# A change to a kernel

A Trainium2 kernel in Tile. Each change is traced through the code before it is run; then its result is given, and at the end why.

## The inputs

The reference program's inputs, by name, type and shape:

~~~text
L0_attn_a_x: float32 [2, 2048, 256]
L0_attn_a_gamma: float32 [256]
L0_attn_a_w_qkva: float32 [768, 256]
L0_attn_b_W_q: float32 [256, 1024]
L0_attn_b_W_k: float32 [256, 1024]
L0_attn_b_W_v: float32 [256, 1024]
L0_attn_b_W_o: float32 [1024, 256]
L0_ffn_W1: float32 [1024, 256]
L0_ffn_b1: float32 [1024]
L0_ffn_W2: float32 [256, 1024]
L0_ffn_b2: float32 [256]
~~~

## The kernel

This version passes the check below.

~~~python
from contextlib import ExitStack
import concourse.bass as bass
import concourse.tile as tile
from concourse import mybir
from concourse.masks import make_identity, make_upper_triangular
from concourse._compat import with_exitstack
FP = mybir.dt.float32
AF = mybir.ActivationFunctionType
ALU = mybir.AluOpType
AX = mybir.AxisListType
P = 128
B, T, D = 2, 2048, 256
ND = D // P
FF = 4 * D
NF = FF // P
H, DK = 16, 64
NPR = H * DK // P
NCH = B * T // P
CPB = T // P
BC = 4
BT = BC * P
NBLK = T // BT
CH = 64
SQ = 32
NQ = P // SQ
HF, HB, HD, HK = NF // 2, BT // 2, D // 2, H * DK // 2
LN_EPS = 1e-5
RMS_EPS = 1e-12
@with_exitstack
def kernel_body(
    ctx: ExitStack,
    tc: tile.TileContext,
    x: bass.AP,
    gamma: bass.AP,
    wqkva_t: bass.AP,
    w_q: bass.AP,
    w_k: bass.AP,
    w_v: bass.AP,
    w_o: bass.AP,
    w1_t: bass.AP,
    b1: bass.AP,
    w2_t: bass.AP,
    b2: bass.AP,
    out: bass.AP,
):
    nc = tc.nc
    xf = x.rearrange("b t d -> (b t) d")
    of = out.rearrange("b t d -> (b t) d")
    const = ctx.enter_context(tc.tile_pool(name="const", bufs=1))
    psum_pool = ctx.enter_context(tc.tile_pool(name="psum", bufs=1, space=bass.MemoryType.PSUM))
    rings = {"ps": list(range(8))}
    def bank(shape, name, tag="ps"):
        ring = rings[tag]
        ring.append(ring.pop(0))
        return psum_pool.tile(shape, FP, tag=f"bank{ring[-1]}", bufs=1, name=name)
    def three_rings():
        order = rings["ps"]
        rings.update(ps=order[:4], uT=order[4:6], oT=order[6:])
    x_sb = const.tile([P, NCH, D], FP, name="x_sb")
    b1_sb = const.tile([P, NF], FP, name="b1_sb")
    b2_sb = const.tile([P, D], FP, name="b2_sb")
    wq = const.tile([P, ND, H * DK], FP, tag="wq", name="wq")
    wk = const.tile([P, ND, H * DK], FP, tag="wk", name="wk")
    wv = const.tile([P, ND, H * DK], FP, tag="wv", name="wv")
    wo = const.tile([P, NPR, D], FP, name="wo")
    ident = const.tile([P, P], FP, name="ident")
    mask2 = const.tile([P, CH], FP, name="mask2")
    mhalf = const.tile([P, BC], FP, name="mhalf")
    wq_t = const.tile([P, 3, HK], FP, tag="wq_t", name="wq_t")
    wk_t = const.tile([P, 3, HK], FP, tag="wk_t", name="wk_t")
    wv_t = const.tile([P, 3, HK], FP, tag="wv_t", name="wv_t")
    norm_pool = ctx.enter_context(tc.tile_pool(name="norm", bufs=2))
    front_ctx = ctx.enter_context(ExitStack())
    early = front_ctx.enter_context(tc.tile_pool(name="early", bufs=1))
    wqkva = early.tile([P, ND, 3 * D], FP, name="wqkva")
    gam = early.tile([P, ND], FP, name="gam")
    w1 = early.tile([P, ND, FF], FP, name="w1")
    w2 = early.tile([P, NF, D], FP, name="w2")
    w1_s = early.tile([P, 3, HF * P], FP, name="w1_s")
    w2_t3 = early.tile([P, 3, HF, HD], FP, name="w2_t3")
    dram = ctx.enter_context(tc.tile_pool(name="dram", bufs=1, space=bass.MemoryType.DRAM))
    blocks = [b * CPB + k * BC for k in range(NBLK) for b in range(B)]
    def rows(ap, g0, n):
        return ap[g0 * P : (g0 + n) * P, :].rearrange("(c p) d -> p c d", p=P)
    for c in range(BC):
        g = blocks[0] + c
        (nc.scalar if c % 2 else nc.sync).dma_start(out=x_sb[:, g, :], in_=xf[g * P : (g + 1) * P, :])
    nc.scalar.dma_start(out=gam, in_=gamma)
    for part in (2, 1, 0):
        cols = slice(part * D, (part + 1) * D)
        nc.sync.dma_start(out=wqkva[:, :, cols], in_=wqkva_t[:, cols].rearrange("(c p) e -> p c e", p=P))
    nc.sync.dma_start(out=x_sb[:, blocks[1] : blocks[1] + BC, :], in_=rows(xf, blocks[1], BC))
    for c in range(ND):
        nc.sync.dma_start(out=w1[:, c, :], in_=w1_t[c * P : (c + 1) * P, :])
    nc.sync.dma_start(out=x_sb[:, blocks[2] : blocks[2] + BC, :], in_=rows(xf, blocks[2], BC))
    nc.sync.dma_start(out=w2, in_=w2_t.rearrange("(c p) e -> p c e", p=P))
    for g0 in blocks[3:]:
        nc.sync.dma_start(out=x_sb[:, g0 : g0 + BC, :], in_=rows(xf, g0, BC))
    for w_sb, w_in in ((wk, w_k), (wq, w_q), (wv, w_v), (wo, w_o)):
        nc.sync.dma_start(out=w_sb, in_=w_in.rearrange("(c p) e -> p c e", p=P))
    make_identity(nc, ident)
    mask = early.tile([P, P], FP, name="mask")
    make_upper_triangular(nc, mask, val=1.0, diag=False)
    nc.gpsimd.affine_select(
        out=mask, in_=mask, compare_op=ALU.not_equal, fill=1.0, base=0,
        pattern=[[-1, P]], channel_multiplier=1,
    )
    for c in range(2):
        r = slice(c * CH, (c + 1) * CH)
        nc.gpsimd.tensor_copy(mask2[r, :], mask[r, r])
    ones = early.tile([P, P], FP, name="ones")
    nc.vector.memset(ones, 1.0)
    nc.gpsimd.memset(mhalf, -0.5)
    nc.gpsimd.dma_start(out=b1_sb, in_=b1)
    nc.gpsimd.dma_start(out=b2_sb, in_=b2.partition_broadcast(P))
    def chunks(g0, n=BC):
        return list(range(g0, g0 + n))
    def norm_stats(pool, cs, rms=False, bias=False, between=None):
        n, g0 = len(cs), cs[0]
        st = pool.tile([P, BC, 6], FP, tag="st", name=f"st{g0}")
        mv = pool.tile([P, BC, 2], FP, tag="mv", name=f"mv{g0}")
        rs = pool.tile([P, BC], FP, tag="rs", name=f"rs{g0}")
        for c, g in enumerate(cs):
            nc.vector.bn_stats(st[:, c, :], x_sb[:, g, :])
            nc.vector.bn_aggr(mv[:, c, :], st[:, c, :])
            if between and c == n // 2 - 1:
                between()
        mean, var = mv[:, :n, 0], mv[:, :n, 1]
        r = rs[:, :n]
        if rms:
            nc.vector.tensor_scalar(r, var, LN_EPS, RMS_EPS * RMS_EPS / D, ALU.add, ALU.mult)
            nc.vector.tensor_tensor(r, r, var, ALU.max)
        else:
            nc.gpsimd.tensor_scalar_add(r, var, LN_EPS)
        nc.gpsimd.tensor_tensor(r, r, mhalf[:, :n], ALU.pow)
        nb = None
        if bias:
            nb = pool.tile([P, BC], FP, tag="nb", name=f"nb{g0}")
            nc.gpsimd.tensor_tensor(nb[:, :n], mean, r, ALU.mult)
            nc.gpsimd.tensor_scalar_mul(nb[:, :n], nb[:, :n], -1.0)
        return mv, rs, nb
    def norm_rows(pool, cs, stats, xn=None, **kw):
        mv, rs, nb = stats
        if xn is None:
            xn = pool.tile([P, len(cs), D], FP, tag="xn", name=f"xn{cs[0]}", **kw)
        for c, g in enumerate(cs):
            if nb is None:
                nc.vector.tensor_scalar(
                    xn[:, c, :], x_sb[:, g, :], mv[:, c, 0:1], rs[:, c : c + 1],
                    ALU.subtract, ALU.mult,
                )
            else:
                nc.scalar.activation(
                    xn[:, c, :], x_sb[:, g, :], AF.Identity,
                    bias=nb[:, c : c + 1], scale=rs[:, c : c + 1],
                )
        return xn
    def norm_turned(pool, cs, xn, rms=False, xnT=None, **kw):
        n, g0 = len(cs), cs[0]
        if xnT is None:
            xnT = pool.tile([P, ND, n * P], FP, tag="xnT", name=f"xnT{g0}", **kw)
        if not rms and ND * n * P <= 512:
            pt = bank([P, ND, n * P], f"pt{g0}")
            for d in range(ND):
                for c in range(n):
                    nc.tensor.transpose(
                        pt[:, d, c * P : (c + 1) * P], xn[:, c, d * P : (d + 1) * P], ident
                    )
            nc.scalar.copy(xnT, pt)
            return xnT
        xn = xn if isinstance(xn, list) else [xn]
        m = n // len(xn)
        for d in range(ND):
            pt = bank([P, n * P], f"pt{g0}_{d}")
            for c in range(n):
                nc.tensor.transpose(
                    pt[:, c * P : (c + 1) * P], xn[c // m][:, c % m, d * P : (d + 1) * P], ident
                )
            if rms:
                nc.scalar.activation(xnT[:, d, :], pt, AF.Copy, scale=gam[:, d : d + 1])
            else:
                nc.scalar.copy(xnT[:, d, :], pt)
        return xnT
    def ternary_sum(pool, w, name, on_vector):
        wf = w.rearrange("p c e -> p (c e)")
        n = wf.shape[1] // D
        part = pool.tile([P, n], FP, tag="part", name=f"part_{name}")
        if on_vector:
            nc.vector.tensor_reduce(
                part, wf.rearrange("p (a e) -> p a e", e=D), AX.X, ALU.add, apply_absolute_value=True
            )
            return part
        for k in range(n):
            size = pool.tile([P, D], FP, tag="abs", name=f"abs_{name}{k}")
            nc.scalar.activation(size, wf[:, k * D : (k + 1) * D], AF.Abs, accum_out=part[:, k : k + 1])
        return part
    def ternary_total(pool, part, name):
        tot = pool.tile([P, 1], FP, tag="tot", name=f"tot_{name}")
        nc.vector.tensor_reduce(tot, part, AX.X, ALU.add)
        return tot
    def ternary_scale(pool, w, tot, name):
        n = w.shape[1] * w.shape[2]
        pm = bank([P, 1], f"pm_{name}")
        nc.tensor.matmul(pm, lhsT=ones, rhs=tot, start=True, stop=True)
        hs = pool.tile([P, 1], FP, tag="hs", name=f"hs_{name}")
        nc.vector.tensor_scalar(hs, pm, 1.0 / (P * n), 1e-8, ALU.mult, ALU.max)
        nc.vector.tensor_scalar_mul(hs, hs, 0.5)
        nhs = pool.tile([P, 1], FP, tag="nhs", name=f"nhs_{name}")
        nc.vector.tensor_scalar_mul(nhs, hs, -1.0)
        return hs, nhs
    def ternary_part(pool, w, scale, part, name):
        hs, nhs = scale
        n = w.shape[1] * w.shape[2] // 4
        wf = w.rearrange("p c e -> p (c e)")[:, part * n : (part + 1) * n]
        t = pool.tile([P, n], FP, tag="t", name=f"t_{name}{part}")
        nc.vector.scalar_tensor_tensor(t, wf, hs, wf, ALU.is_gt, ALU.subtract)
        nc.vector.scalar_tensor_tensor(t, wf, nhs, t, ALU.is_lt, ALU.subtract)
        nc.gpsimd.tensor_tensor(wf, wf, t, ALU.subtract)
    def scan_part(pool, g0, n, xnT, e, last, between=None):
        nt = n * P
        ps = []
        for part in (2, 1, 0):
            pq = bank([P, BT], f"pq{g0}_{e}_{part}")
            col = part * D + e * P
            for d in range(ND):
                nc.tensor.matmul(
                    pq[:, :nt], lhsT=wqkva[:, d, col : col + P], rhs=xnT[:, d, :],
                    start=(d == 0), stop=(d == ND - 1),
                )
            ps.append(pq[:, :nt])
            if part == 2 and between:
                between()
        pa, pkv, pq = ps
        a = pool.tile([P, BT], FP, tag="a", name=f"a{g0}_{e}")
        nc.scalar.activation(a[:, :nt], pa, AF.Sigmoid)
        sc = pool.tile([P, BT], FP, tag="sc", name=f"sc{g0}_{e}")
        nc.vector.tensor_tensor_scan(sc[:, :nt], a[:, :nt], pkv, last.get(e, 0.0), ALU.mult, ALU.add)
        end = pool.tile([P, 1], FP, tag="end", bufs=6, name=f"end{g0}_{e}")
        nc.gpsimd.tensor_copy(end, sc[:, nt - 1 : nt])
        last[e] = end
        y = pool.tile([P, BT], FP, tag="y", name=f"y{g0}_{e}")
        nc.vector.tensor_tensor(y[:, :nt], sc[:, :nt], pq, ALU.mult)
        return y
    def scan_add(g0, n, ys):
        for e, y in enumerate(ys):
            py = bank([P, BC, P], f"py{g0}_{e}")
            for c in range(n):
                nc.tensor.transpose(py[:, c, :], y[:, c * P : (c + 1) * P], ident)
            xs = x_sb[:, g0 : g0 + n, e * P : (e + 1) * P]
            nc.vector.tensor_tensor(xs, xs, py[:, :n, :], ALU.add)
    def ffn_weights_in():
        lo, hi = slice(0, HF * P), slice(HF * P, FF)
        A11, A12, A21, A22 = w1[:, 0, lo], w1[:, 1, lo], w1[:, 0, hi], w1[:, 1, hi]
        S1, S2, S3, S4 = w1_s[:, 0, :], w1_s[:, 1, :], A21, w1_s[:, 2, :]
        nc.gpsimd.tensor_tensor(S1, A21, A22, ALU.add)
        nc.gpsimd.tensor_tensor(S2, S1, A11, ALU.subtract)
        nc.gpsimd.tensor_tensor(S3, A11, A21, ALU.subtract)
        nc.gpsimd.tensor_tensor(S4, A12, S2, ALU.subtract)
    def ffn_weights_out(first):
        lo, hi = slice(0, HF), slice(HF, NF)
        l, r = slice(0, HD), slice(HD, D)
        B11, B12, B21, B22 = w2[:, lo, l], w2[:, lo, r], w2[:, hi, l], w2[:, hi, r]
        T1, T2, T3, T4 = w2_t3[:, 0], w2_t3[:, 1], B12, w2_t3[:, 2]
        if first:
            nc.gpsimd.tensor_tensor(T1, B12, B11, ALU.subtract)
        else:
            nc.gpsimd.tensor_tensor(T2, B22, T1, ALU.subtract)
            nc.gpsimd.tensor_tensor(T3, B22, B12, ALU.subtract)
            nc.gpsimd.tensor_tensor(T4, B21, T2, ALU.subtract)
    kept = {}
    def ffn_weights_away():
        for nm, w in (("w1", w1), ("w1_s", w1_s), ("w2", w2), ("w2_t3", w2_t3)):
            kept[nm] = dram.tile(w.shape, FP, tag=f"d{nm}", name=f"d{nm}")
            nc.sync.dma_start(out=kept[nm], in_=w)
    def ffn_weights_back(nm, tag):
        w = const.tile(kept[nm].shape, FP, tag=tag, name=f"{nm}_back")
        nc.scalar.dma_start(out=w, in_=kept[nm])
        return w
    def weights_kv(w, t):
        l, r = slice(0, HK), slice(HK, H * DK)
        B11, B12, B21, B22 = w[:, 0, l], w[:, 0, r], w[:, 1, l], w[:, 1, r]
        T1, T2, T3, T4 = t[:, 0, :], t[:, 1, :], B12, t[:, 2, :]
        nc.gpsimd.tensor_tensor(T1, B12, B11, ALU.subtract)
        nc.gpsimd.tensor_tensor(T2, B22, T1, ALU.subtract)
        nc.gpsimd.tensor_tensor(T3, B22, B12, ALU.subtract)
        nc.gpsimd.tensor_tensor(T4, B21, T2, ALU.subtract)
    def ffn_rows(pool, g0, xnT, ts=None):
        if ts is None:
            t = pool.tile([P, 4, HB], FP, tag="xT", bufs=1, name=f"xT{g0}")
            ts = [t[:, i, :] for i in range(4)]
        l, r = slice(0, HB), slice(HB, BT)
        B11, B12, B21, B22 = xnT[:, 0, l], xnT[:, 0, r], xnT[:, 1, l], xnT[:, 1, r]
        T1, T2, T3, T4 = ts
        nc.gpsimd.tensor_tensor(T1, B12, B11, ALU.subtract)
        nc.gpsimd.tensor_tensor(T2, B22, T1, ALU.subtract)
        nc.gpsimd.tensor_tensor(T3, B22, B12, ALU.subtract)
        nc.gpsimd.tensor_tensor(T4, B21, T2, ALU.subtract)
        return xnT, ts
    def ffn_in(g0, rhs, hT, tags=("ps", "ps", "ps"), apart=False):
        xnT, (T1, T2, T3, T4) = rhs
        l, r = slice(0, HB), slice(HB, BT)
        lo, hi = slice(0, HF * P), slice(HF * P, FF)
        A11, A12, S3, A22 = w1[:, 0, lo], w1[:, 1, lo], w1[:, 0, hi], w1[:, 1, hi]
        S1, S2, S4 = w1_s[:, 0, :], w1_s[:, 1, :], w1_s[:, 2, :]
        B11, B21, B22 = xnT[:, 0, l], xnT[:, 1, l], xnT[:, 1, r]
        X, Y, Z = {}, {}, {}
        def product(at, a, name, tag, A, Bm):
            new = a not in at
            if new:
                at[a] = bank([P, 2, HB], f"h{name}{g0}_{a}", tag)
            for j in range(2):
                f = 2 * a + j
                nc.tensor.matmul(
                    at[a][:, j, :], lhsT=A[:, f * P : (f + 1) * P], rhs=Bm,
                    start=(new and j == 0), stop=True, skip_group_check=True,
                )
        def C(i, k, a):
            return hT[a + (2 if i == 2 else 0)][:, :, l if k == 1 else r]
        def gelu(i, k, a, src=None):
            for j in range(2):
                f = 2 * a + j + (HF if i == 2 else 0)
                out = C(i, k, a)[:, j, :]
                nc.scalar.activation(
                    out, out if src is None else src[:, j, :], AF.Gelu, bias=b1_sb[:, f : f + 1]
                )
        def p1(a):
            product(X, a, "x", tags[0], A11, B11)
            nc.scalar.copy(C(1, 1, a), X[a])
            if apart:
                nc.vector.tensor_tensor(C(1, 1, a), C(1, 1, a), Y[a], ALU.add)
        def p2(a):
            product(Y, a, "y", tags[1], A12, B21)
            if apart:
                return
            nc.vector.tensor_tensor(C(1, 1, a), C(1, 1, a), Y[a], ALU.add)
            if a == 1:
                gelu(1, 1, 0)
        def p6(a):
            product(X, a, "x", tags[0], S2, T2)
            nc.scalar.copy(C(1, 2, a), X[a])
            if apart:
                gelu(1, 1, a)
            elif a == 0:
                gelu(1, 1, 1)
        def p5(a):
            product(Z, a, "z", tags[2], S1, T1)
            nc.vector.tensor_copy(C(2, 2, a), Z[a])
        def p7(a):
            product(X, a, "x", tags[0], S3, T3)
            nc.vector.tensor_tensor(C(2, 2, a), C(2, 2, a), X[a], ALU.add)
            gelu(2, 2, a)
        def p3(a):
            product(Z, a, "z", tags[2], S4, B22)
            nc.vector.tensor_tensor(C(1, 2, a), C(1, 2, a), Z[a], ALU.add)
            if a == 1 or apart:
                gelu(1, 2, a)
        def p4(a):
            product(X, a, "x", tags[0], A22, T4)
            if a == 0 and not apart:
                gelu(1, 2, a)
            gelu(2, 1, a, X[a])
        if apart:
            order = [(p, a) for a in range(2) for p in (p2, p1, p5, p6, p7, p3, p4)]
        else:
            order = (
                (p1, 0), (p2, 0), (p1, 1), (p2, 1), (p6, 0), (p5, 0), (p6, 1), (p7, 0), (p5, 1), (p7, 1),
                (p3, 0), (p4, 0), (p3, 1), (p4, 1),
            )
        for p, a in order:
            p(a)
            yield
    def ffn_out(sums, g0, hT, store=False, tags=("ps", "ps", "ps")):
        l, r = slice(0, HB), slice(HB, BT)
        A11, A12 = [h[:, :, l] for h in hT[:2]], [h[:, :, l] for h in hT[2:]]
        A21, A22 = [h[:, :, r] for h in hT[:2]], [h[:, :, r] for h in hT[2:]]
        cl, cr = slice(0, HD), slice(HD, D)
        lo, hi = slice(0, HF), slice(HF, NF)
        B11, B21, B22, T3 = w2[:, lo, cl], w2[:, hi, cl], w2[:, hi, cr], w2[:, lo, cr]
        T1, T2, T4 = (w2_t3[:, i] for i in range(3))
        banks = {}
        def combine(out, a, b, op):
            for h in range(2):
                nc.vector.tensor_tensor(out[h], a[h], b[h], op)
        def product(name, tag, A, Bm, i, k):
            new = name not in banks
            if new:
                banks[name] = bank([P, 2, HD], f"o{name}{g0}", tag)
            for c in range(2):
                for f in range(HF):
                    nc.tensor.matmul(
                        banks[name][:, c, :], lhsT=A[f // 2][:, f % 2, c * P : (c + 1) * P], rhs=Bm[:, f, :],
                        start=(new and c == 0 and f == 0), stop=(f == HF - 1), skip_group_check=True,
                    )
            g = g0 + 2 * (i - 1)
            xs = x_sb[:, g : g + 2, cl if k == 1 else cr]
            nc.vector.tensor_tensor(xs, xs, banks[name], ALU.add)
        def room():
            t = next(sums)
            return [t[:, :2, :], t[:, 2:, :]]
        S1, S2 = room(), room()
        combine(S1, A21, A22, ALU.add)
        combine(S2, S1, A11, ALU.subtract)
        yield
        product("x", tags[0], A11, B11, 1, 1)
        S3, S4 = room(), room()
        combine(S3, A11, A21, ALU.subtract)
        combine(S4, A12, S2, ALU.subtract)
        yield
        product("z", tags[2], S1, T1, 2, 2)
        yield
        product("x", tags[0], S2, T2, 1, 2)
        yield
        product("y", tags[1], A12, B21, 1, 1)
        yield
        product("x", tags[0], S3, T3, 2, 2)
        yield
        product("z", tags[2], S4, B22, 1, 2)
        if store:
            nc.sync.dma_start(out=rows(of, g0, 2), in_=x_sb[:, g0 : g0 + 2, :])
        yield
        product("x", tags[0], A22, T4, 2, 1)
        if store:
            nc.sync.dma_start(out=rows(of, g0 + 2, 2), in_=x_sb[:, g0 + 2 : g0 + 4, :])
    def hidden_sums(pool, g0):
        t = pool.tile([P, 4, HF, HB], FP, tag="hS", bufs=1, name=f"hS{g0}")
        return (t[:, i] for i in range(4))
    def ffn_bias(g0):
        xs = x_sb[:, g0 : g0 + BC, :]
        nc.gpsimd.tensor_tensor(xs, xs, b2_sb.unsqueeze(1).to_broadcast([P, BC, D]), ALU.add)
    def hidden(pool, g0):
        t = pool.tile([P, NF, BT], FP, tag="hT", bufs=1, name=f"hT{g0}")
        return [t[:, 2 * i : 2 * i + 2, :] for i in range(NF // 2)]
    def run(steps, n=None):
        for _ in steps if n is None else zip(range(n), steps):
            pass
    def front(scan_pool, ffn_pool, tern_pool, then, later):
        last = [{} for _ in range(B)]
        units = [(blocks[0], 2), (blocks[0] + 2, 2)] + [(g0, BC) for g0 in blocks[1:]]
        st, xn, xnT, ys, fst, fn = {}, {}, {}, {}, {}, {}
        def s_(u, bias=True, between=None):
            g0, n = units[u]
            st[u] = norm_stats(scan_pool, chunks(g0, n), rms=True, bias=bias, between=between)
        def r_(u):
            xn[u] = norm_rows(scan_pool, chunks(*units[u]), st.pop(u))
        def t_(u):
            xnT[u] = norm_turned(scan_pool, chunks(*units[u]), xn.pop(u), rms=True)
        def q_(u, e, between=None):
            g0, n = units[u]
            ys.setdefault(u, []).append(scan_part(scan_pool, g0, n, xnT[u], e, last[g0 // CPB], between))
        def a_(u):
            scan_add(*units[u], ys.pop(u))
        def fs_(i):
            fst[i] = norm_stats(ffn_pool, chunks(blocks[i]), bias=True)
        def fr_(i):
            fn[i] = norm_rows(ffn_pool, chunks(blocks[i]), fst.pop(i), bufs=1)
        def ft_(i):
            fn[i] = norm_turned(ffn_pool, chunks(blocks[i]), fn[i], bufs=1)
        def fw_(i):
            fn[i] = ffn_rows(ffn_pool, blocks[i], fn[i])
        def tern(w, scale, part):
            ternary_part(tern_pool, w, scale, part, "w1" if w is w1 else "w2")
        scales = {}
        def quarters_1():
            scales[1] = ternary_scale(tern_pool, w1, tot1, "w1")
            tern(w1, scales[1], 0)
            tern(w1, scales[1], 1)
        def quarters_2():
            scales[2] = ternary_scale(tern_pool, w2, tot2, "w2")
            tern(w2, scales[2], 0)
        s_(0, bias=False)
        r_(0)
        s_(1, bias=False)
        r_(1)
        t_(0)
        q_(0, 0)
        s_(2)
        t_(1)
        q_(0, 1)
        tot1 = ternary_total(tern_pool, ternary_sum(tern_pool, w1, "w1", True), "w1")
        r_(2)
        q_(1, 0)
        s_(3)
        a_(0)
        t_(2)
        q_(1, 1)
        r_(3)
        q_(2, 0, quarters_1)
        sum2 = ternary_sum(tern_pool, w2, "w2", False)
        s_(4)
        a_(1)
        tern(w1, scales[1], 2)
        t_(3)
        q_(2, 1)
        r_(4)
        tern(w1, scales[1], 3)
        ffn_weights_in()
        tot2 = ternary_total(tern_pool, sum2, "w2")
        q_(3, 0)
        fs_(0)
        a_(2)
        t_(4)
        q_(3, 1, quarters_2)
        fr_(0)
        tern(w2, scales[2], 1)
        q_(4, 0)
        fs_(1)
        a_(3)
        tern(w2, scales[2], 2)
        ft_(0)
        q_(4, 1)
        fw_(0)
        tern(w2, scales[2], 3)
        for i in range(len(blocks)):
            u = i + 4
            g0 = blocks[i]
            hT = hidden(ffn_pool, g0)
            if i > 2 and i - 3 < len(later):
                later[i - 3]()
            if i == 2:
                ffn_weights_away()
            steps = ffn_in(g0, fn.pop(i), hT)
            run(steps, 4)
            if i == 0:
                ffn_weights_out(True)
                ffn_weights_out(False)
            elif i + 1 == len(blocks):
                then[0]()
            def middle():
                run(steps, 3)
                if u < len(units):
                    a_(u)
            def outputs():
                run(steps, 2)
                if i + 1 < len(blocks):
                    fr_(i + 1)
                else:
                    then[1]()
                if i > 0 and u + 1 < len(units):
                    r_(u + 1)
                run(steps, 2)
            def rest():
                nonlocal steps
                middle()
                run(steps)
                steps = ffn_out(hidden_sums(ffn_pool, g0), g0, hT)
                outputs()
            if i == 0:
                s_(5, between=rest)
            else:
                rest()
            run(steps, 1)
            if i + 1 < len(blocks):
                ft_(i + 1)
                fw_(i + 1)
                ffn_bias(blocks[i + 1])
                if i == 0:
                    r_(5)
                elif i == 1:
                    ffn_bias(blocks[0])
            else:
                then[2]()
            run(steps, 2)
            if u + 1 < len(units):
                t_(u + 1)
            run(steps)
            if u + 1 < len(units):
                q_(u + 1, 0)
            if i + 2 < len(blocks):
                fs_(i + 2)
            if u + 2 < len(units):
                s_(u + 2)
            if u + 1 < len(units):
                q_(u + 1, 1)
    def attention(keep, pool, state, last):
        halves = [slice(0, CH), slice(CH, P)]
        def feats(h, p):
            return slice(p * P + h * DK, p * P + (h + 1) * DK)
        steps = [(b, n) for n in range(CPB) for b in range(B)]
        d = [dict() for _ in steps]
        before = {}
        act, dve = nc.scalar.copy, nc.vector.tensor_copy
        def pair_sums(n):
            x = pairs[n]
            S = pool.tile([P, 4, P], FP, tag="S", bufs=1, name=f"S{n}")
            l, r = slice(0, P), slice(P, 2 * P)
            x11, x12, x21, x22 = x[:, 0, l], x[:, 1, l], x[:, 0, r], x[:, 1, r]
            for o, a, b_, op in (
                (S[:, 0, :], x21, x22, ALU.add), (S[:, 1, :], S[:, 0, :], x11, ALU.subtract),
                (S[:, 2, :], x11, x21, ALU.subtract), (S[:, 3, :], x12, S[:, 1, :], ALU.subtract),
            ):
                nc.gpsimd.tensor_tensor(o, a, b_, op)
            pairs[n] = x, S
        class Seven:
            def __init__(self, n, nm, tag):
                x, S = pairs[n]
                self.n, self.nm, self.tag = n, nm, tag
                l, r = slice(0, P), slice(P, 2 * P)
                lo, hi = slice(0, HK), slice(HK, 2 * HK)
                w, c = {"qT": (wq, wq_t), "kN": (wk, wk_t), "vN": (wv, wv_t)}[nm]
                self.A = {
                    1: x[:, 0, l], 2: x[:, 1, l], 4: x[:, 1, r],
                    3: S[:, 3, :], 5: S[:, 0, :], 6: S[:, 1, :], 7: S[:, 2, :],
                }
                self.B = {
                    1: w[:, 0, lo], 7: w[:, 0, hi], 2: w[:, 1, lo], 3: w[:, 1, hi],
                    4: c[:, 2, :], 5: c[:, 0, :], 6: c[:, 1, :],
                }
            def take(self):
                shape = [P, NPR, P] if self.nm == "qT" else [P, H * DK]
                bufs = 3 if self.nm == "kN" else 4
                o = [keep.tile(shape, FP, tag=self.nm, bufs=bufs, name=f"{self.nm}{b}_{self.n}") for b in range(B)]
                for b in range(B):
                    d[B * self.n + b][self.nm] = o[b]
                if self.nm == "qT":
                    lo, hi = slice(0, NPR // 2), slice(NPR // 2, NPR)
                    self.C = {11: o[0][:, lo, :], 12: o[0][:, hi, :], 21: o[1][:, lo, :], 22: o[1][:, hi, :]}
                else:
                    lo, hi = slice(0, HK), slice(HK, 2 * HK)
                    self.C = {11: o[0][:, lo], 12: o[0][:, hi], 21: o[1][:, lo], 22: o[1][:, hi]}
            def product(self, at, i, tag=None):
                new = tag is not None
                shape = [P, NPR // 2, P] if self.nm == "qT" else [P, HK]
                if new:
                    setattr(self, at, bank(shape, f"h{self.nm}{self.n}_{at}", tag))
                to = getattr(self, at)
                if self.nm == "qT":
                    for j in range(NPR // 2):
                        nc.tensor.matmul(
                            to[:, j, :], lhsT=self.B[i][:, j * P : (j + 1) * P], rhs=self.A[i],
                            start=(new and j == 0), stop=True, skip_group_check=True,
                        )
                else:
                    nc.tensor.matmul(
                        to, lhsT=self.A[i], rhs=self.B[i], start=new, stop=True, skip_group_check=True
                    )
            def add(self, c, at):
                nc.vector.tensor_tensor(self.C[c], self.C[c], getattr(self, at), ALU.add)
            def go(self, *which):
                for i in which:
                    if i == 2:
                        self.product("Y", 2, "ps")
                    elif i == 1:
                        self.take()
                        self.product("X", 1, self.tag)
                        act(self.C[11], self.X)
                    elif i == 0:
                        self.add(11, "Y")
                    elif i == 5:
                        self.product("Z", 5, self.tag)
                        act(self.C[22], self.Z)
                    elif i == 6:
                        self.product("X", 6)
                        act(self.C[12], self.X)
                    elif i == 7:
                        self.product("X", 7)
                        self.add(22, "X")
                    elif i == 3:
                        self.product("Z", 3)
                        self.add(12, "Z")
                    elif i == 4:
                        self.product("X", 4)
                        act(self.C[21], self.X)
        def turned(src, s, nm, tag):
            b, n = steps[s]
            t = pool.tile([P, NPR, P], FP, tag=tag, bufs=2, name=f"{nm}{b}_{n}")
            for g in range(2):
                pt = bank([P, 4, P], f"h{nm}{b}_{n}_{g}")
                for j in range(4):
                    nc.tensor.transpose(pt[:, j, :], src(4 * g + j), ident)
                nc.vector.tensor_copy(t[:, 4 * g : 4 * g + 4, :], pt)
            d[s][nm] = t
        mask8 = mask2.unsqueeze(1).to_broadcast([P, NPR, CH])
        def products(s, left, nm):
            b, n = steps[s]
            banks = [bank([P, NPR, CH], f"h{nm}{b}_{n}_{h}") for h in range(2)]
            for p in range(NPR):
                for c in range(2):
                    for h in range(2):
                        nc.tensor.matmul(
                            banks[h][halves[c], p, :], lhsT=d[s][left][halves[h], p, halves[c]],
                            rhs=d[s]["qT"][halves[h], p, halves[c]], start=True, stop=True,
                        )
            d[s][nm] = pool.tile([P, 2, NPR, CH], FP, tag=nm, bufs=1, name=f"{nm}{b}_{n}")
            for h in range(2):
                nc.vector.tensor_tensor(d[s][nm][:, h], banks[h], mask8, ALU.mult)
        def inter(s, sums, nm):
            b, n = steps[s]
            banks = [bank([P, NPR, CH], f"h{nm}{b}_{n}_{c}", nm) for c in range(2)]
            for p in range(NPR):
                for c in range(2):
                    if d[s][sums][c] is None:
                        continue
                    for h in range(2):
                        nc.tensor.matmul(
                            banks[c][halves[h ^ c], p, :], lhsT=d[s][sums][c][halves[h], p, :],
                            rhs=d[s]["qT"][halves[h], p, halves[c]],
                            start=(p == 0), stop=False, skip_group_check=True,
                        )
            d[s][nm + "b"] = banks
        def intra(s, sums, nat, pm, nm):
            b, n = steps[s]
            banks = d[s][nm + "b"]
            for p in range(NPR):
                for c in range(2):
                    for h in range(2):
                        nc.tensor.matmul(
                            banks[c][halves[h ^ c], p, :], lhsT=d[s][nat][halves[c], feats(h, p)],
                            rhs=d[s][pm][halves[c], h, p, :],
                            start=(d[s][sums][c] is None and p == 0), stop=True,
                            skip_group_check=True,
                        )
        def evict(s, nm, copy=act):
            b, n = steps[s]
            banks = d[s][nm + "b"]
            t = pool.tile([P, NPR, P], FP, tag=nm, bufs=2 if nm == "uT" else 1, name=f"{nm}{b}_{n}")
            copy(t[:, :, halves[0]], banks[0])
            for h in range(2):
                copy(t[halves[h], :, halves[1]], banks[1][halves[h ^ 1], :, :])
            d[s][nm] = t
        def update(s, left, right, sums):
            b, n = steps[s]
            prev = before.get((b, sums))
            last = n == CPB - 1
            banks = [bank([P, NPR, DK], f"h{sums}{b}_{n}_{c}") for c in range(1 if last else 2)]
            for p in range(NPR):
                for c in range(len(banks)):
                    for h in range(2):
                        nc.tensor.matmul(
                            banks[c][halves[h], p, :], lhsT=d[s][left][halves[c], feats(h, p)],
                            rhs=d[s][right][halves[c], feats(h, p)], start=True, stop=True,
                        )
            d[s][sums] = [prev]
            for c in range(len(banks)):
                t = state.tile([P, NPR, DK], FP, tag=f"{sums}{b}", bufs=3, name=f"{sums}{b}_{n}_{c}")
                if prev is None:
                    nc.vector.tensor_copy(t, banks[c])
                else:
                    nc.vector.tensor_tensor(t, prev, banks[c], ALU.add)
                d[s][sums].append(t)
                prev = t
            before[b, sums] = prev
        def outward(s, half):
            b, n = steps[s]
            if half == 0:
                d[s]["y"] = bank([P, D], f"hy{b}_{n}")
            py = d[s]["y"]
            for p in range(half * NPR // 2, (half + 1) * NPR // 2):
                nc.tensor.matmul(
                    py, lhsT=d[s]["oT"][:, p, :], rhs=wo[:, p, :],
                    start=(p == 0), stop=(p == NPR - 1),
                )
            if half == 1:
                xs = x_sb[:, b * CPB + n, :]
                nc.vector.tensor_tensor(xs, xs, py, ALU.add)
                d[s].clear()
        def turn_squares(s, nm, src):
            b, n = steps[s]
            sq = pool.tile([P, NQ, SQ, NPR], FP, tag="sq", bufs=2, name=f"s{nm}{b}_{n}")
            nc.vector.transpose(sq.rearrange("p b j q -> p b q j"), src)
            dr = dram.tile([NQ, SQ, NQ, SQ * NPR], FP, tag=f"d{nm}", bufs=3, name=f"d{nm}{b}_{n}")
            nc.sync.dma_start(out=dr.rearrange("a i b c -> (a i) b c"), in_=sq.rearrange("p b j q -> p b (j q)"))
            d[s]["d" + nm] = dr
        def turn_rows(s, nm):
            b, n = steps[s]
            raw = pool.tile([P, P, NPR], FP, tag="raw", bufs=2, name=f"r{nm}{b}_{n}")
            for b_ in range(NQ):
                nc.sync.dma_start(
                    out=raw[b_ * SQ : (b_ + 1) * SQ].rearrange("i (a j) q -> i a (j q)", a=NQ),
                    in_=d[s]["d" + nm][:, :, b_, :].rearrange("a i c -> i a c"),
                )
            d[s]["r" + nm] = raw
        def turn_end(s, nm):
            b, n = steps[s]
            t = pool.tile([P, NPR, P], FP, tag=nm, bufs=1, name=f"{nm}{b}_{n}")
            act(t, d[s]["r" + nm].rearrange("p t q -> p q t"))
            d[s][nm] = t
        def keys_out(s):
            turn_squares(s, "kT", d[s]["kN"].rearrange("t (q b i) -> t b q i", q=NPR, b=NQ))
        def units_out(s):
            turn_squares(s, "uN", d[s]["uT"].rearrange("f q (b i) -> f b q i", b=NQ))
        def units_end(s):
            turn_end(s, "uN")
            d[s]["uN"] = d[s]["uN"].rearrange("p a e -> p (a e)")
        def units(s):
            uT = d[s]["uT"]
            turned(lambda p: uT[:, p, :], s, "uN", "raw")
            d[s]["uN"] = d[s]["uN"].rearrange("p a e -> p (a e)")
        NS = len(steps)
        pair_sums(0)
        stats = norm_stats(norm_pool, pair(1), bias=True)
        k, q = Seven(0, "kN", "uT"), Seven(0, "qT", "oT")
        k.go(2, 1)
        q.go(2, 1)
        k.go(0, 5, 6)
        q.go(0, 5, 6)
        xn = norm_rows(norm_pool, pair(1), stats)
        k.go(7, 3)
        keys_out(0)
        turn_rows(0, "kT")
        q.go(7)
        k.go(4)
        q.go(3, 4)
        v = Seven(0, "vN", "oT")
        v.go(2, 1)
        v.go(0, 5, 6)
        update(0, "kN", "kN", "S")
        v.go(7, 3)
        keys_out(1)
        turn_end(0, "kT")
        for s in range(NS):
            first, n = s % 2 == 0, s // 2
            more = n + 1 < CPB
            inter(s, "S", "uT")
            products(s, "kT", "p1")
            if first and n + 2 < CPB:
                stats = norm_stats(norm_pool, pair(n + 2), bias=True)
            elif s == NS - 4:
                last.stats()
            elif s == NS - 2:
                last.second_stats()
            if s == 0:
                v.go(4)
                pairs[1] = norm_turned(norm_pool, pair(1), xn, bufs=1)
                pair_sums(1)
            if s % 2 == 1 and more:
                q, v = Seven(n + 1, "qT", "uT"), Seven(n + 1, "vN", "oT")
            if s == 1:
                q.go(2)
                v.go(2)
                keys_out(s + 1)
            elif s % 2 == 1 and s + 1 < NS:
                keys_out(s + 1)
            if s == 2:
                k = Seven(n + 1, "kN", "uT")
                k.go(2)
            if first and s > 0:
                units_end(s - 1)
            if s >= 3:
                outward(s - 3, 1)
            intra(s, "S", "kN", "p1", "uT")
            if s >= 2:
                intra(s - 2, "M", "vN", "p2", "oT")
            if s + 1 < NS:
                turn_rows(s + 1, "kT")
            evict(s, "uT")
            if not more:
                if s >= 2:
                    evict(s - 2, "oT")
                last.begin(first)
                fill = last.fill
                fill(2)
                if not first:
                    units_end(s - 1)
                    units(s)
                fill(2)
            elif first:
                if s != 2:
                    k = Seven(n + 1, "kN", "uT")
                    k.go(2)
                k.go(1)
                if s >= 2:
                    evict(s - 2, "oT")
                k.go(0, 5)
            else:
                if s >= 2:
                    evict(s - 2, "oT", dve)
                units_end(s - 1)
                units_out(s)
                turn_rows(s, "uN")
                if s > 1:
                    q.go(2)
                    v.go(2)
                q.go(1)
                v.go(1)
                q.go(0, 5)
                v.go(0, 5)
                q.go(6)
                v.go(6)
            if s == NS - 4:
                last.rows()
            elif s == NS - 1:
                last.second_rows()
            if s + 1 < NS:
                update(s + 1, "kN", "kN", "S")
            if s >= 1:
                update(s - 1, "uN", "vN", "M")
            if s == NS - 1:
                update(s, "uN", "vN", "M")
            elif first:
                units_out(s)
            if not more:
                fill(2)
            elif first:
                k.go(6, 3, 7)
            else:
                v.go(7)
                q.go(7)
                v.go(3, 4)
                q.go(3)
            if s + 1 < NS:
                turn_end(s + 1, "kT")
            if s >= 1:
                inter(s - 1, "M", "oT")
                products(s - 1, "uT", "p2")
            if not more:
                fill(1)
            elif first:
                k.go(4)
                if n + 2 < CPB:
                    xn = norm_rows(norm_pool, pair(n + 2), stats)
            else:
                q.go(4)
            if not first and s + 2 < NS:
                keys_out(s + 2)
            if first:
                turn_rows(s, "uN")
            if not first and n + 2 < CPB:
                pairs[n + 2] = norm_turned(norm_pool, pair(n + 2), xn, bufs=1)
                pair_sums(n + 2)
            elif s == NS - 3:
                last.turned()
            if s == NS - 4:
                last.weights("w1")
            elif s == NS - 3:
                last.weights("w2")
            if s >= 2:
                outward(s - 2, 0)
        last.out()
        outward(NS - 3, 1)
        intra(NS - 2, "M", "vN", "p2", "oT")
        evict(NS - 2, "oT")
        last.out()
        inter(NS - 1, "M", "oT")
        products(NS - 1, "uT", "p2")
        outward(NS - 2, 0)
        outward(NS - 2, 1)
        intra(NS - 1, "M", "vN", "p2", "oT")
        evict(NS - 1, "oT")
        last.out()
        outward(NS - 1, 0)
        outward(NS - 1, 1)
    pairs = {}
    def pair(n):
        return [b * CPB + n for b in range(B)]
    def attention_stats():
        pairs[0] = norm_stats(norm_pool, pair(0), bias=True)
    def attention_rows():
        pairs[0] = norm_rows(norm_pool, pair(0), pairs[0])
    def attention_turned():
        pairs[0] = norm_turned(norm_pool, pair(0), pairs[0], bufs=1)
    class Last:
        g0 = blocks[0]
        def __init__(self, keep, pool):
            self.keep, self.pool = keep, pool
        def room(self, tag, shape, name):
            return self.keep.tile(shape, FP, tag=tag, bufs=3 if tag == "kN" else 4, name=f"{name}{self.g0}")
        def stats(self, g0=None):
            g0 = self.g0 if g0 is None else g0
            self.st = [norm_stats(norm_pool, chunks(g0 + c, 2), bias=True) for c in (0, 2)]
        def rows(self, g0=None):
            g0 = self.g0 if g0 is None else g0
            self.xn = [norm_rows(norm_pool, chunks(g0 + c, 2), st) for c, st in zip((0, 2), self.st)]
        def second_stats(self):
            self.stats(blocks[1])
        def second_rows(self):
            self.rows(blocks[1])
        def turned(self):
            xnT = self.room("qT", [P, ND, BT], "xnT")
            norm_turned(None, chunks(self.g0), self.xn, xnT=xnT)
            ts = const.tile([P, 4, HB], FP, tag="wq_t", name="xT_last")
            self.rhs = ffn_rows(None, self.g0, xnT, [ts[:, i, :] for i in range(4)])
            ffn_bias(self.g0)
        def weights(self, nm):
            nonlocal w1, w1_s, w2, w2_t3
            if nm == "w1":
                w1, w1_s = ffn_weights_back("w1", "wk"), ffn_weights_back("w1_s", "wk_t")
            else:
                w2, w2_t3 = ffn_weights_back("w2", "wv"), ffn_weights_back("w2_t3", "wv_t")
        def begin(self, first):
            if first:
                self.hT = [None] * 4
                self.steps = ffn_in(self.g0, self.rhs, self.hT, ("uT", "ps", "uT"), apart=True)
            for i in range(2):
                at = 2 * i + (0 if first else 1)
                self.hT[at] = self.room("kN" if first else "vN", [P, 2, BT], f"hT{at}_")
        def fill(self, n):
            run(self.steps, n)
        def out(self):
            if not hasattr(self, "outs"):
                sums = (self.room(tag, [P, HF, HB], f"hS{i}_") for i, tag in enumerate(("qT", "qT", "kN", "vN")))
                self.outs = ffn_out(sums, self.g0, self.hT, True, ("uT", "ps", "oT"))
            run(self.outs, 1)
    by_hand = {
        mybir.EngineType.PE, mybir.EngineType.DVE, mybir.EngineType.Activation, mybir.EngineType.Pool,
    }
    with (
        tc.tile_pool(name="scan", bufs=2) as scan_pool,
        tc.tile_pool(name="ffn1", bufs=2) as ffn_pool,
        tc.tile_pool(name="tern", bufs=2) as tern_pool,
        tc.manual_schedule(engines=by_hand),
    ):
        warm = bank([P, P], "warm")
        for _ in range(12):
            nc.tensor.matmul(warm, lhsT=ones, rhs=ones, start=True, stop=True)
        table = scan_pool.tile([P, 1], FP, tag="table", name="table")
        nc.scalar.activation(table, ones[:, :1], AF.Sigmoid)
        front(
            scan_pool, ffn_pool, tern_pool, (attention_stats, attention_rows, attention_turned),
            [(lambda w=w, t=t: weights_kv(w, t)) for w, t in ((wk, wk_t), (wq, wq_t), (wv, wv_t))],
        )
    front_ctx.close()
    three_rings()
    with tc.tile_pool(name="keep", bufs=3) as keep_pool:
        with (
            tc.tile_pool(name="attn", bufs=1) as attn_pool,
            tc.tile_pool(name="state", bufs=1) as state_pool,
            tc.manual_schedule(engines=by_hand),
        ):
            last = Last(keep_pool, attn_pool)
            attention(keep_pool, attn_pool, state_pool, last)
        with tc.tile_pool(name="ffn2", bufs=1) as ffn_pool, tc.manual_schedule(engines=by_hand):
            tags = ("uT", "ps", "oT")
            steps = last.outs
            for i, g0 in enumerate(blocks):
                more = i + 1 < len(blocks)
                if more:
                    g1 = blocks[i + 1]
                if i > 0:
                    hT = hidden(ffn_pool, g0)
                    steps = ffn_in(g0, rhs, hT, tags)
                    run(steps, 4)
                    if more:
                        st = norm_stats(ffn_pool, chunks(g1), bias=True)
                    run(steps)
                    steps = ffn_out(hidden_sums(ffn_pool, g0), g0, hT, True, tags)
                    run(steps, 1)
                    if more:
                        xn = norm_rows(ffn_pool, chunks(g1), st)
                else:
                    xn = last.xn
                run(steps, 4 if i > 0 else 2)
                if more:
                    rhs = ffn_rows(ffn_pool, g1, norm_turned(ffn_pool, chunks(g1), xn))
                    ffn_bias(g1)
                run(steps)
def kernel(**inputs):
    import numpy as _np
    import concourse.bacc as _bacc
    import concourse.tile as _tile
    from concourse import mybir as _mybir
    from concourse.bass_utils import run_bass_kernel_spmd as _run
    def given(name):
        return _np.asarray(inputs[name])
    laid_out = {
        "x": given("L0_attn_a_x"),
        "gamma": given("L0_attn_a_gamma").reshape(ND, P).T,
        "wqkva_t": given("L0_attn_a_w_qkva").T,
        "w_q": given("L0_attn_b_W_q"),
        "w_k": given("L0_attn_b_W_k"),
        "w_v": given("L0_attn_b_W_v"),
        "w_o": given("L0_attn_b_W_o"),
        "w1_t": given("L0_ffn_W1").T,
        "b1": given("L0_ffn_b1").reshape(NF, P).T,
        "w2_t": given("L0_ffn_W2").T,
        "b2": given("L0_ffn_b2"),
    }
    nc = _bacc.Bacc("TRN2", target_bir_lowering=False, num_devices=1)
    arrays, args = {}, []
    for name, a in laid_out.items():
        a = _np.ascontiguousarray(a)
        arrays[f"in_{name}_dram"] = a
        args.append(nc.dram_tensor(f"in_{name}_dram", a.shape, _mybir.dt.from_np(a.dtype), kind="ExternalInput").ap())
    out = nc.dram_tensor("out_0_dram", (B, T, D), _mybir.dt.float32, kind="ExternalOutput").ap()
    with _tile.TileContext(nc) as tc:
        kernel_body(tc, *args, out)
    r = _run(nc, [arrays], core_ids=[0])
    return r.results[0]["out_0_dram"]
~~~

## The check

Each version is built for the chip and then run in the instruction-level simulator with its race detector on. The run must end, and the outputs must be finite and agree with the reference within bounds. A version can fail by a data race, a semaphore race, a deadlock, NaN or inf, wrong values, a read of memory that it has not written, or a refusal by the build. The simulator fills memory that was never written with NaN and refuses most reads of bytes that still belong to an earlier tile. Tile gives a tile its slot at its first write; tiles of one tag take their slots in the order in which the code first writes them, while other ready work may be reordered; a deadlock over slots is found when the kernel is built.

## Change 1, to the kernel above

~~~diff
--- before.py
+++ after.py
@@ -272,10 +272,13 @@
         for nm, w in (("w1", w1), ("w1_s", w1_s), ("w2", w2), ("w2_t3", w2_t3)):
             kept[nm] = dram.tile(w.shape, FP, tag=f"d{nm}", name=f"d{nm}")
             nc.sync.dma_start(out=kept[nm], in_=w)
-    def ffn_weights_back(nm, tag):
-        w = const.tile(kept[nm].shape, FP, tag=tag, name=f"{nm}_back")
-        nc.scalar.dma_start(out=w, in_=kept[nm])
-        return w
+    def ffn_weights_back(w):
+        for nm, t in w.items():
+            flat = "p c e -> p (c e)" if len(t.shape) == 3 else "p c f e -> p (c f e)"
+            t, k = t.rearrange(flat), kept[nm].rearrange(flat)
+            for c in range(0, t.shape[1], 2 * D):
+                nc.scalar.dma_start(out=t[:, c : c + 2 * D], in_=k[:, c : c + 2 * D])
+                yield
     def weights_kv(w, t):
         l, r = slice(0, HK), slice(HK, H * DK)
         B11, B12, B21, B22 = w[:, 0, l], w[:, 0, r], w[:, 1, l], w[:, 1, r]
@@ -833,8 +836,9 @@
             if s == 2:
                 k = Seven(n + 1, "kN", "uT")
                 k.go(2)
-            if first and s > 0:
+            if s > 0 and (first or not more):
                 units_end(s - 1)
+            last.part()
             if s >= 3:
                 outward(s - 3, 1)
             intra(s, "S", "kN", "p1", "uT")
@@ -850,7 +854,6 @@
                 fill = last.fill
                 fill(2)
                 if not first:
-                    units_end(s - 1)
                     units(s)
                 fill(2)
             elif first:
@@ -876,9 +879,8 @@
                 v.go(0, 5)
                 q.go(6)
                 v.go(6)
-            if s == NS - 4:
-                last.rows()
-            elif s == NS - 1:
+            last.part()
+            if s == NS - 1:
                 last.second_rows()
             if s + 1 < NS:
                 update(s + 1, "kN", "kN", "S")
@@ -886,8 +888,8 @@
                 update(s - 1, "uN", "vN", "M")
             if s == NS - 1:
                 update(s, "uN", "vN", "M")
-            elif first:
-                units_out(s)
+            if first and not more:
+                turn_end(s + 1, "kT")
             if not more:
                 fill(2)
             elif first:
@@ -897,7 +899,10 @@
                 q.go(7)
                 v.go(3, 4)
                 q.go(3)
-            if s + 1 < NS:
+            last.part()
+            if first:
+                units_out(s)
+            if more:
                 turn_end(s + 1, "kT")
             if s >= 1:
                 inter(s - 1, "M", "oT")
@@ -908,6 +913,8 @@
                 k.go(4)
                 if n + 2 < CPB:
                     xn = norm_rows(norm_pool, pair(n + 2), stats)
+                else:
+                    last.rows()
             else:
                 q.go(4)
             if not first and s + 2 < NS:
@@ -920,9 +927,11 @@
             elif s == NS - 3:
                 last.turned()
             if s == NS - 4:
-                last.weights("w1")
+                last.weights(True)
             elif s == NS - 3:
-                last.weights("w2")
+                last.part(2)
+                last.weights(False)
+            last.part()
             if s >= 2:
                 outward(s - 2, 0)
         last.out()
@@ -970,12 +979,18 @@
             ts = const.tile([P, 4, HB], FP, tag="wq_t", name="xT_last")
             self.rhs = ffn_rows(None, self.g0, xnT, [ts[:, i, :] for i in range(4)])
             ffn_bias(self.g0)
-        def weights(self, nm):
+        def weights(self, one):
             nonlocal w1, w1_s, w2, w2_t3
-            if nm == "w1":
-                w1, w1_s = ffn_weights_back("w1", "wk"), ffn_weights_back("w1_s", "wk_t")
+            pairs = (("w1", "wk"), ("w1_s", "wk_t")) if one else (("w2", "wv"), ("w2_t3", "wv_t"))
+            w = {nm: const.tile(kept[nm].shape, FP, tag=tag, name=f"{nm}_back") for nm, tag in pairs}
+            if one:
+                w1, w1_s = w.values()
             else:
-                w2, w2_t3 = ffn_weights_back("w2", "wv"), ffn_weights_back("w2_t3", "wv_t")
+                w2, w2_t3 = w.values()
+            self.parts = ffn_weights_back(w)
+        def part(self, n=1):
+            if hasattr(self, "parts"):
+                run(self.parts, n)
         def begin(self, first):
             if first:
                 self.hT = [None] * 4
~~~

### Trace

1. The hunks in order.
 - `ffn_weights_back(w)` becomes a generator. It flattens each tile and its `kept` copy, issues one scalar-queue DMA per 2*D = 512 columns, and yields after each.
 - `units_end(s - 1)` is also called in the early place when `not more`, followed by `last.part()`.
 - The later `units_end(s - 1)` is removed.
 - `last.rows()` leaves its place before `update`, and a second `last.part()` comes in.
 - `units_out(s)` moves later for even s. For s = NS-2, `turn_end(s + 1, "kT")` moves ahead of `fill(2)`.
 - A third `last.part()` is added, then `units_out(s)`, then `turn_end` only if `more`.
 - `last.rows()` now sits in the `else` of `n + 2 < CPB`, after `k.go(4)`.
 - `last.weights(True)` runs at NS-4. At NS-3, `last.part(2)` and `last.weights(False)` run. One `last.part()` follows in every iteration.
 - `Last.weights` takes tiles under tags wk, wk_t, wv, wv_t and sets `self.parts`. `part(n)` runs n steps of it.

2. Constants: CPB = 16 and B = 2, so NS = 32. D = 256, FF = 1024, NF = 8, HF = 4, HD = 128. The steps of interest are s = 28 (n = 14, first, more), s = 29 (n = 14, not first, more), and s = 30 and 31 (n = 15, not more).

3. Does the early `units_end` at s = 31 overwrite something live? It writes tag uN, bufs 1. The earlier holder, uN(29), is written at s = 30 and read last by `update(s - 1, "uN", "vN", "M")` at s = 30. The raw rows of uN(30) come from `turn_rows(s, "uN")` at the end of s = 30. The source exists and the slot is free. `units(31)` then takes tag raw, still after `units_end(30)` has been issued. This closes.

4. Does `turn_end(31, "kT")` at s = 30 come too early? Its raw tile is filled by `turn_rows(s + 1, "kT")` before `evict(s, "uT")` of the same iteration. The kT tag has bufs 1, and kT(30) is read by `products(s, "kT", "p1")` at the top of s = 30. At s = 31, `s + 1 < NS` was false before and `more` is false now, so nothing is called. For s < 30, `more` is true and the call stays. Exactly one kT per step.

5. Moving `units_out(s)`: for even s it was called under `elif first`, which for s below 31 always applied. Now `if first` covers the same steps. It still precedes `turn_rows(s, "uN")`. Between the old and new places no other sq tile is taken; `keys_out` comes later and only for odd s. The uT tile it reads has bufs 2 and is not replaced before `evict(s + 1, "uT")`. Order kept.

6. `last.rows()`: in the branch `elif first` with `more`, `n + 2 < CPB` is false only for n = 14, that is s = 28. `last.stats()` ran at the top of s = 28. `last.turned()` reads `self.xn` at s = 29. Two xn tiles fit bufs 2, because the xn of pair(15) was consumed by the `norm_turned` at s = 27. One call, with its producer in front.

7. Shapes and legality of the DMAs. The w1 tile [P, 2, 1024] and w1_s [P, 3, 512] take the three-dimensional string; w2 [P, 8, 256] likewise; w2_t3 [P, 3, 4, 128] takes the four-dimensional one. Both sides are fp32 with equal widths, and the partition dimension stays first. The local `pairs` in `weights` hides the outer name only inside that method.

8. Do the slots come free without a cycle on the Activation queue? wk and wk_t are read last by the kN products for n = 15, issued through `k.go(4)` at s = 28, before `last.weights(True)`. wv and wv_t are read last by `v.go(3, 4)` at s = 29, before `last.weights(False)`. The waiting DMA stands behind work whose products PE has in front of it. No cycle appears.

9. Is every chunk issued before the generator is replaced? Widths: w1 has 2*1024 = 2048 columns, so c = 0, 512, 1024, 1536: 4 chunks. w1_s has 3*512 = 1536 columns, so c = 0, 512, 1024: 3 chunks. Total 7. `run(self.parts, n)` uses `zip(range(n), steps)`. `range` is exhausted first, so exactly n steps are taken, one DMA each.
 - s = 28: the three earlier `last.part()` calls find no `parts`. After `weights(True)`, the final one issues chunk 1.
 - s = 29: after the `units_end` test, chunk 2; before the NS-1 test, chunk 3; after the `more` branches, chunk 4; `last.part(2)`, chunks 5 and 6.
 - Then `last.weights(False)` sets `self.parts = ffn_weights_back(w)`, and the old generator is dropped with one chunk left.

 The dictionary order is w1 then w1_s, so chunks 5 and 6 are w1_s columns 0..511 and 512..1023. Columns 1024..1535, namely `w1_s[:, 2, :]`, are never written under the new tile.

10. Could another line write them? `ffn_weights_in` writes `w1_s[:, 2, :]` of the early tile, whose saved copy lies in DRAM. It is not called after the rebinding. `weights_kv` writes the old wk_t tile only. No other write to w1_s_back is printed.

11. Who reads them? `ffn_in` sets `S1, S2, S4 = w1_s[:, 0, :], w1_s[:, 1, :], w1_s[:, 2, :]`, run lazily at the first `fill`, after the rebinding. With `apart=True` the order for a = 0 is p2, p1, p5, p6, p7, p3, p4. At s = 30 the fills are 2, 2, 2 and 1, seven steps, so p3(0) is issued: `product(Z, a, "z", tags[2], S4, B22)`. Its lhsT lies in the unwritten third. Those bytes hold T4 of the earlier wk_t tile, 2 KiB per partition.

12. The second set: w2 gives 4 chunks and w2_t3 gives 3, total 7. s = 29 issues one at its end, s = 30 issues four, s = 31 issues two of its four calls' worth and exhausts the generator. `ffn_out` starts after the loop, so that set is complete.

13. Weighing: slots, orderings and the second set of loads hold. The first set is one DMA short on every schedule. The first consumer is the S4 product at s = 30, which reads bytes that the new tile never received and that still carry the previous tile's data. The check refuses such a read before output values are compared. The forecast is a read of unwritten or stale tile memory.

Verdict before the run: it reads memory that it has not written, or goes out of bounds (chance of passing: 3 in 100).

### Result

The version read memory that it had not written, or went out of bounds.

~~~text
RuntimeError: Attempt to read data for sbuf tensor w1_s_back_13149 (id: 868) accessed memory that's potentially conflicting with
  - wk_t_72 (line 70, id: 17)
~~~

## Trying a fix

Step 9 found this: seven chunks, six issued before `last.weights(False)` replaces `self.parts`. The message's read of `w1_s_back_13149` (id 868) meeting `wk_t_72` (line 70, id 17) is the S4 read of step 11. The repair must supply the seventh chunk before the replacement.

~~~diff
--- before.py
+++ after.py
@@ -930,5 +930,5 @@
                 last.weights(True)
             elif s == NS - 3:
-                last.part(2)
+                last.part(3)
                 last.weights(False)
             last.part()
~~~

With three steps there, the first set gets 1 + 3 + 3 = 7 chunks, so all of `w1_s_back` is written before `fill` reads it. The second set still gets 1 + 4 + 2 = 7 before `ffn_out`. The added DMA waits only for kN products issued at s = 28, and it takes no new slot. The remaining risk is that the moved `units_end`, `turn_end` or `last.rows` hides a second fault; their orders were recounted and appear sound. Chance of passing: 92 in 100.

The patched version passed the check.

The run confirms that draining the seventh piece before replacement suffices; the patched version was not run on a chip. The patch cures the fault, keeps the split, and gives up only spacing: three pieces go back to back. Draining inside `weights` would also serve. "waits only for kN products" is false: the copy in `kept` must have landed too. The S4 reader is likely, since the message names no instruction.

## Why change 1 failed

The deciding rule is the check's: it refuses most reads of bytes that still belong to an earlier tile, the one in the message among them. Before the change, one `dma_start(out=w, in_=kept[nm])` over each whole tile protected these lines, since no piece could be left behind. By the code a chip is harmed too: the S4 products would use attention weight sums in place of FFN weights.

The trace in hindsight. Step 9 decided it; its counts recompute correctly. Step 11 named the likely reader, and the seven steps that the four `fill` calls at s = 30 take do reach `p3(0)`.

Step 10 is false: "`weights_kv` writes the old wk_t tile only". It is called for `wk`, `wq` and `wv`, and writes `wk_t`, `wq_t` and `wv_t` as well as `w[:, 0, r]` of each through T3. None of these is the new `w1_s`, so the finding stands.

The pass of the patched version leaves the moved `units_end`, `turn_end`, `units_out` and `last.rows()` without a fault in the simulator, as a group; no run tested any of them alone.

To carry over. When a whole-tile load is split into a generator drained piecemeal between other work, count the pieces against the drain calls made before the generator is replaced and before the first read of each piece.
